# A change to a kernel

A Trainium2 kernel in raw Bass. Each change is traced through the code before it is run; then its result is given, and at the end why.

## The inputs

From the reference program:

~~~python
kernel_name = 'mk_adaln_d2_jaxref_r4_621a87'
~~~

The reference program's inputs, by name, type and shape:

~~~text
L0_attn_x: float32 [4, 1024, 256]
L0_attn_W_in: float32 [256, 1024]
L0_attn_conv_w: float32 [512, 4]
L0_attn_conv_b: float32 [512]
L0_attn_W_x: float32 [512, 33]
L0_attn_dt_w: float32 [512]
L0_attn_dt_b: float32 [512]
L0_attn_A_log: float32 [512, 16]
L0_attn_D: float32 [512]
L0_attn_W_out: float32 [512, 256]
L0_ffn_Wr: float32 [256, 8]
L0_ffn_W1: float32 [8, 256, 384]
L0_ffn_W2: float32 [8, 384, 256]
L0_ffn_W3: float32 [8, 256, 384]
L0_c: float32 [4, 256]
L0_wmod: float32 [256, 1536]
L1_attn_Wqkv: float32 [3072, 256]
L1_attn_Wo: float32 [256, 1024]
L1_ffn_gate_w: float32 [16, 256]
L1_ffn_w1: float32 [16, 256, 512]
L1_ffn_w2: float32 [16, 512, 256]
L1_c: float32 [4, 256]
L1_wmod: float32 [256, 1536]
~~~

## The kernel

This version passes the check below. Parts that the changes do not touch are left out, as marked.

~~~python
from contextlib import ExitStack
import numpy as np
import concourse.bass as bass
from concourse import mybir
ALU = mybir.AluOpType
ACT = mybir.ActivationFunctionType
F32 = mybir.dt.float32
U32, I32 = mybir.dt.uint32, mybir.dt.int32
AX_X = mybir.AxisListType.X
P = 128
B, T, E = 4, 1024, 256
TILES = B * T // P
TPB = T // P
KE = E // P
EPS_LN = 1e-5
DI, NS, DC = 512, 16, 4
MD = DI // P
CH = 512
CPB = T // CH
CT = CH // P
# ... lines 21 to 23 left out
RING_B = 2
# ... lines 25 to 27 left out
TILES0 = SLOTS0 // P
HEADS, DH = 8, 128
EXPERTS1, F1 = 16, 512
# ... lines 31 to 36 stand in the diff
class Shared:
    pass
class Semaphores:
    def __init__(self, nc, prefix):
        self.nc, self.prefix, self.taken = nc, prefix, []
    def __enter__(self):
        return self
    def __call__(self, name):
        self.taken.append(self.nc.alloc_semaphore(self.prefix + name))
        return self.taken[-1]
    def __exit__(self, *failure):
        if not any(failure):
            self.nc.clear_and_free_semaphores(self.taken)
            self.nc.all_engine_barrier()
# ... lines 51 to 57 left out
def phase_prepare(nc, d, sh):
    with ExitStack() as ctx:
        sb = lambda name, shape: ctx.enter_context(nc.sbuf_tensor(name, shape, F32))
        sem = ctx.enter_context(Semaphores(nc, "prep_"))
# ... lines 62 to 64 left out
        rows = sb("rows", [P, 2, 6, E])
# ... lines 66 to 68 left out
        c_in, wmod_in, a_in, x_in = sem("c_in"), [sem("wmod0_in"), sem("wmod1_in")], sem("a_in"), [sem(f"x{b}_in") for b in range(B)]
        small_in, c_ready, mod_done, a_exp = sem("small_in"), sem("c_ready"), sem("mod_done"), sem("a_exp")
        rows_ready, rows_out, chain = sem("rows_ready"), sem("rows_out"), sem("chain")
        ident_set, wx_set = sem("ident_set"), sem("wx_set")
        block = ctx.enter_context(nc.Block())
        @block.sync
        def _(sp):
# ... lines 76 to 95 left out
        def _(pool):
            nc.gpsimd.memset(sh.zeros[:], 0.0)
            nc.gpsimd.memset(sh.ident[:], 0.0).then_inc(ident_set, 1)
            pool.wait_ge(ident_set, 1)
            nc.gpsimd.affine_select(out=sh.ident[:], in_=sh.ident[:], compare_op=ALU.not_equal, fill=1.0, base=0,
                                    pattern=[[-1, P]], channel_multiplier=1).then_inc(ident_set, 1)
        @block.scalar
        def _(act):
            act.wait_ge(c_in, 16)
            nc.scalar.activation(c_act[:], c_t[:], ACT.Silu).then_inc(c_ready, 1)
            act.wait_ge(a_in, 16)
            nc.scalar.activation(a_log[:], a_log[:], ACT.Exp).then_inc(a_exp, 1)
        @block.tensor
        def _(pe):
            pe.wait_ge(c_ready, 1)
            for l in range(2):
                pe.wait_ge(wmod_in[l], 16)
                for n in range(3):
                    for k in range(KE):
                        last = nc.tensor.matmul(mod_ps[0:B, l, n, :], c_act[:, l, k, :], wmod[:, l, k, n * 512:(n + 1) * 512],
                                                start=(k == 0), stop=(k == KE - 1))
                last.then_inc(mod_done, 1)
        @block.vector
        def _(dve):
# ... lines 120 to 122 left out
            for l in range(2):
                dve.wait_ge(mod_done, l + 1)
                for j in range(6):
                    src = mod_ps[0:B, l, j // 2, (j % 2) * E:(j % 2 + 1) * E]
                    dst = rows[0:B, l, j, :]
# ... lines 128 to 159 left out
def load_mods(sp, d, sh, layer, part, mods_in):
    sp.dma_start(sh.mods[:], d["mod_rows"][layer, 3 * part:3 * part + 3].partition_broadcast(P)).then_inc(mods_in, 16)
def norm_rows(nc, dve, sh, half, rows, half_ready, row_ready, rows_freed):
    ring = rows.shape[1]
# ... lines 164 to 180 left out
def phase_norm_turn(nc, d, sh):
    with ExitStack() as ctx:
        sb = lambda name, shape: ctx.enter_context(nc.sbuf_tensor(f"nt_{name}", shape, F32))
        sem = ctx.enter_context(Semaphores(nc, "nt_"))
# ... lines 185 to 188 left out
        mods_in, var_ready, std_ready, chain = sem("mods_in"), sem("var_ready"), sem("std_ready"), sem("chain")
        half_ready, row_ready, turn_done, turn_copied = sem("half_ready"), sem("row_ready"), sem("turn_done"), sem("turn_copied")
        stored = [sem(f"stored{i}") for i in range(CPB)]
        block = ctx.enter_context(nc.Block())
        @block.sync
        def _(sp):
            load_mods(sp, d, sh, 0, 0, mods_in)
            with sp.Fori(0, B) as b:
                for th in range(CPB):
                    sp.wait_ge(turn_copied, b * TPB + (th + 1) * CT + 4)
                    sp.dma_start(d["h_turned"][bass.ds(b * CPB + th, 1)].rearrange("o p k t -> (o p) k t"),
                                 h_chunk[:, th]).then_inc(stored[th], 16)
            for th in range(CPB):
                sp.wait_ge(stored[th], 16 * B + 1)
        @block.scalar
        def _(act):
            act.wait_ge(var_ready, 1)
            nc.scalar.activation(sh.var[:], sh.var[:], ACT.Sqrt).then_inc(std_ready, 1)
            with act.Fori(0, B) as b:
                for j in range(TPB):
                    if j % CT == 0:
                        act.wait_ge(stored[j // CT], b * 16 + 1)
                    act.wait_ge(turn_done, b * TPB + j + 5)
                    nc.scalar.copy(h_chunk[:, j // CT, :, (j % CT) * P:(j % CT + 1) * P], turned[j % 4][:]).then_inc(turn_copied, 1)
        @block.tensor
        def _(pe):
            pe.sem_inc(turn_done, 4)
            pe.sem_inc(turn_copied, 4)
            pe.sem_inc(row_ready, 4)
            for th in range(CPB):
                pe.sem_inc(stored[th], 1)
            with pe.Fori(0, B) as b:
                for j in range(TPB):
                    pe.wait_ge(row_ready, b * TPB + j + 5)
                    pe.wait_ge(turn_copied, b * TPB + j + 1)
                    for k in range(KE):
                        last = nc.tensor.transpose(turned[j % 4][:, k, :], h_row[:, j % 4, k * P:(k + 1) * P], sh.ident[:])
                    last.then_inc(turn_done, 1)
        @block.vector
        def _(dve):
            link = link_on(dve, chain)
            finish_stats(nc, dve, link, sh, var_ready, std_ready)
            dve.wait_ge(mods_in, 16)
            norm_rows(nc, dve, sh, half, h_row, half_ready, row_ready, lambda b, j: dve.wait_ge(turn_done, b * TPB + j + 1))
# ... lines 233 to 235 left out
def phase_mamba(nc, d, sh):
    with ExitStack() as ctx:
        sb = lambda name, shape: ctx.enter_context(nc.sbuf_tensor(name, shape, F32))
        ps = lambda name, shape: ctx.enter_context(nc.psum_tensor(name, shape, F32))
        sem = ctx.enter_context(Semaphores(nc, "ss_"))
        CHUNKS, HALVES, GH = B * CPB, MD // 2, NS // 2
        HS, GS = 2 * NS, 4
        GC = HALVES * GH
        OWN = (1, 5)
        PE_GROUPS = (0, 2, 3, 1, 4, 6, 5, 7)
        OTHER = tuple(g for g in range(GH) if g not in OWN)
        NO, NV = len(OWN), len(OTHER)
        RING_DA, RING_DBX, RING_H, RING_B, RING_C = 4, 3, 6, 2, 3
# ... lines 249 to 263 left out
        y_ps = [ps(f"y_ps{i}", [P, CH]) for i in range(2)]
# ... lines 265 to 274 left out
        S = {n: sem(n) for n in names}
# ... lines 276 to 278 left out
        block = ctx.enter_context(nc.Block())
# ... lines 280 to 287 left out
            return c * GC + hf * GH + g + 1
        def hc_at(c, s):
# ... lines 290 to 296 stand in the diff
                sp.wait_ge(S["bc_copied"], c + 1)
                sp.dma_start(d["bc_rows"][c], bc_sb[0:2 * NS, :]).then_inc(S["bc_stored"], 16)
            def load_b(c, hf, g):
# ... lines 300 to 304 left out
                sp.dma_start(b_all[:, at % RING_B], d["bc_rows"][c, 2 * g:2 * g + 2].partition_broadcast(P)).then_inc(b_loaded[at % RING_B], 16)
            def load_c(c, hf, g):
# ... lines 307 to 316 left out
                sp.dma_start(c_all[:, at % RING_C], d["bc_rows"][c, NS + 2 * g:NS + 2 * g + 2].partition_broadcast(P)).then_inc(c_loaded[at % RING_C], 16)
# ... lines 318 to 321 left out
                sp.dma_start(h_in[:, p], d["h_turned"][c]).then_inc(h_loaded[p], 16)
            def fill(c, g):
# ... lines 324 to 338 stand in the diff
                    hf, g = i // GH, i % GH
                    if i == GC - 2 and c + 1 < CHUNKS:
# ... lines 341 to 354 left out
        def _(pe):
# ... lines 356 to 455 left out
        def _(act):
# ... lines 457 to 524 left out
                nc.scalar.copy(sh.x[:, tile:tile + 2, :], proj_ps[pair][:].rearrange("p (i e) -> p i e", i=2)).then_inc(S["out_added"], 1)
# ... lines 526 to 701 left out
def phase_route(nc, d, sh):
    NE = EXPERTS0
    RT = 4
    with ExitStack() as ctx:
        sb = lambda name, shape, dt=F32: ctx.enter_context(nc.sbuf_tensor(f"rt_{name}", shape, dt))
        ps = lambda name, shape: ctx.enter_context(nc.psum_tensor(f"rt_{name}", shape, F32))
        sem = ctx.enter_context(Semaphores(nc, "rt_"))
# ... lines 709 to 715 left out
        cand = sb("cand", [P, TILES, NE])
        rank = sb("rank", [P, TILES, NE])
        mask = sb("mask", [P, 2, TILES, NE])
        both = sb("both", [P, TILES, NE])
        iota_e = sb("iota_e", [P, TILES, NE])
        top = sb("top", [P, 2, TILES])
        idx = sb("idx", [P, TILES])
# ... lines 723 to 726 left out
        before = sb("before", [P, NE, TILES])
# ... lines 728 to 731 left out
        offs = sb("offs", [P, NE])
        slot = sb("slot", [P, 2, TILES])
        wsum = sb("wsum", [P, TILES])
# ... lines 735 to 745 left out
        block = ctx.enter_context(nc.Block())
        @block.sync
        def _(sp):
            load_mods(sp, d, sh, 0, 1, mods_in)
            sp.dma_start(gate_w[:], d["L0_ffn_Wr"].rearrange("(k p) n -> p k n", p=P)).then_inc(gate_in, 16)
            with sp.Fori(0, B) as b:
                for th in range(CPB):
                    sp.wait_ge(row_ready, b * TPB + (th + 1) * CT + 4)
                    sp.dma_start(h_rows[:, bass.ds(b * TPB + th * CT, CT), :], row8[:, th * CT:(th + 1) * CT, :]).then_inc(rows_copied[th], 16)
            for e in range(EXPERTS0):
                for i, name in enumerate(("L0_ffn_W1", "L0_ffn_W3")):
                    sp.dma_start(sh.w13[:, e, i], d[name][e].rearrange("(k p) f -> p k f", p=P)).then_inc(sh.e0_w_in, 16)
                sp.dma_start(sh.w2_0[:, e], d["L0_ffn_W2"][e].rearrange("(m p) f -> p m f", p=P)).then_inc(sh.e0_w_in, 16)
# ... lines 759 to 781 left out
        def _(act):
            act.wait_ge(var_ready, 1)
            nc.scalar.activation(sh.var[:], sh.var[:], ACT.Sqrt).then_inc(std_ready, 1)
            with act.Fori(0, B) as b:
                for j in range(TPB):
                    act.wait_ge(row_turned, b * TPB + j + 1 + TPB)
                    act.wait_ge(logits_done, b * TPB + j + 1)
                    nc.scalar.copy(h_tr[:, j % RT], turned[j % RT][:]).then_inc(turn_copied, 1)
                act.wait_ge(logits_done, b * TPB + TPB + RT)
                nc.scalar.copy(logits[:, bass.ds(b * TPB, TPB), :], logit_ps[:]).then_inc(logits_copied, 1)
            act.wait_ge(logits_copied, B + 1)
            act.sem_inc(score_ready, 1)
            act.wait_ge(gap_ready, 1)
            nc.scalar.activation(sh.weight[:, 1], sh.weight[:, 1], ACT.Exp).then_inc(exp_ready, 1)
# ... lines 796 to 880 left out
def phase_experts0(nc, d, sh):
    U = 4
    with ExitStack() as ctx:
        sb = lambda name, shape: ctx.enter_context(nc.sbuf_tensor(f"e0_{name}", shape, F32))
        ps = lambda name, shape: ctx.enter_context(nc.psum_tensor(f"e0_{name}", shape, F32))
        sem = ctx.enter_context(Semaphores(nc, "e0_"))
        w13, w2 = sh.w13, sh.w2_0
        xs = sb("xs", [P, U, E])
# ... lines 889 to 892 left out
        ys = sb("ys", [P, U, E])
# ... lines 894 to 897 left out
        y_ps = ps("y_ps", [P, E])
        x_in, y_out = [sem(f"x_in{i}") for i in range(U)], [sem(f"y_out{i}") for i in range(U)]
        x_turned, x_copied, h_done, silu_done, prod_done, p_turned, p_copied, y_done, y_copied = (
            sem(n) for n in "x_turned x_copied h_done silu_done prod_done p_turned p_copied y_done y_copied".split())
        block = ctx.enter_context(nc.Block())
# ... lines 903 to 912 left out
        exists = lambda j: not isinstance(j, int) or 0 <= j < TILES0
        early = lambda j, n: isinstance(j, int) and j < n
        @block.sync
        def _(sp):
# ... lines 917 to 924 left out
            def body(j, r, q):
                if exists(j + 2):
                    load(j + 2, (r + 2) % U)
                if exists(j - 2):
                    store(j - 2, (r - 2) % U)
# ... lines 930 to 937 left out
        def _(pe):
# ... lines 939 to 970 left out
            def body(j, r, q):
                hidden(j, r)
                if exists(j - 1):
                    turn_p(j - 1, (r - 1) % U)
                if exists(j + 1):
                    turn_x(j + 1, (r + 1) % U, q + (r + 1) // U)
                if exists(j - 2):
                    output(j - 2, (r - 2) % U)
# ... lines 979 to 985 left out
        def _(act):
# ... lines 987 to 1001 left out
            def body(j, r, q):
                silu(j, r)
                if exists(j + 1):
                    copy_x(j + 1, (r + 1) % U)
                if exists(j - 2):
                    copy_y(j - 2, (r - 2) % U, q - (1 if r < 2 else 0))
# ... lines 1008 to 1014 left out
        def _(dve):
            def copy_p(j, r):
                dve.wait_ge(p_turned, j + 1)
                if not early(j, 2):
                    dve.wait_ge(y_done, j - 1)
                nc.vector.tensor_copy(pt[:, r % 2], p_ps[:]).then_inc(p_copied, 1)
            def multiply(j, r):
                dve.wait_ge(silu_done, j + 1)
                if not early(j, 2):
                    dve.wait_ge(p_turned, j - 1)
                nc.vector.tensor_tensor(prod[:, r % 2], act_h[:, r % 2], g_ps[r % 2][:], ALU.mult).then_inc(prod_done, 1)
            def body(j, r, q):
                if exists(j - 1):
                    copy_p(j - 1, (r - 1) % U)
                multiply(j, r)
            tiles(dve, body)
            copy_p(TILES0 - 1, U - 1)
def phase_experts1(nc, d, sh):
    S1 = CAP1 // P
    HALF = CAP1 // 2
    with ExitStack() as ctx:
        sb = lambda name, shape: ctx.enter_context(nc.sbuf_tensor(f"e1_{name}", shape, F32))
        ps = lambda name, shape: ctx.enter_context(nc.psum_tensor(f"e1_{name}", shape, F32))
# ... lines 1038 to 1052 stand in the diff
        def experts(eng, body):
            for r in range(2):
                body(r, r, 0)
            with eng.Fori(1, EXPERTS1 // 2 - 1) as q:
                for r in range(2):
                    body(q * 2 + r, r, q)
            for r in range(2):
                body(EXPERTS1 - 2 + r, r, EXPERTS1 // 2 - 1)
        exists = lambda e: not isinstance(e, int) or e < EXPERTS1
# ... lines 1062 to 1071 stand in the diff
                one = bass.ds(e, 1)
# ... lines 1073 to 1088 stand in the diff
                if t == 0:
                    pe.wait_ge(x_in[r], q * 16 + 16)
                if not early(e, 1) or t >= 2:
                    pe.wait_ge(x_copied, e * S1 + t - 1)
# ... lines 1093 to 1095 left out
            def hidden(e, r, q):
                pe.wait_ge(x_copied, (e + 1) * S1)
                pe.wait_ge(w1_in[r], q * 16 + 16)
                for n in range(NH):
                    m, part = n // 2, n % 2
# ... lines 1101 to 1116 left out
            def body(e, r, q):
                hidden(e, r, q)
                for t in range(S1):
                    if exists(e + 1):
                        turn_x(e + 1, 1 - r, q + r, t)
                    output(e, r, q, t)
# ... lines 1123 to 1126 left out
        def _(act):
            def body(e, r, q):
                for n in range(NH):
                    m, part = n // 2, n % 2
                    act.wait_ge(h_done, e * NH + n + 1)
                    if n == 0 and not early(e, 1):
                        act.wait_ge(y_done, e * S1)
                    nc.scalar.activation(hid[:, m, part * HALF:(part + 1) * HALF], h_ps[n % 4][:], ACT.Gelu).then_inc(h_act, 1)
            experts(act, body)
        @block.vector
        def _(dve):
            def copy_x(e, r, t):
                dve.wait_ge(x_turned, e * S1 + t + 1)
# ... lines 1140 to 1198 stand in the diff
    N = HEADS * TPB
    PROJECT = (1, 2, 3, 5, 6, 7)
    PAIRS, NE = TPB // 2, EXPERTS1
    PIECES = 3 * CPB
    with ExitStack() as ctx:
        sb = lambda name, shape: ctx.enter_context(nc.sbuf_tensor(f"at_{name}", shape, F32))
        ps = lambda name, shape: ctx.enter_context(nc.psum_tensor(f"at_{name}", shape, F32))
        sem = ctx.enter_context(Semaphores(nc, "at_"))
# ... lines 1207 to 1211 left out
        tmp = sb("tmp", [P, 2, E])
        rows = sb("rows", [P, 4, E])
        hidden_pos = sb("later", [P, P])
# ... lines 1215 to 1222 left out
        r_turned = gated[:].rearrange("p j (k t) -> p j k t", k=KE)
        s_ps = [ps(f"s_ps{i}", [P, T]) for i in range(2)]
        pt_ps = [ps(f"pt_ps{i}", [P, CT, P]) for i in range(2)]
# ... lines 1226 to 1232 stand in the diff
        mask = sb("mask", [P, 2, TPB, NE])
# ... lines 1234 to 1253 stand in the diff
            with eng.Fori(1, B - 1) as b:
                body(b, False, False)
            body(B - 1, False, True)
        @block.sync
        def _(sp):
            load_mods(sp, d, sh, 1, 0, S["mods_in"])
            sp.dma_start(gate0[:], d["mod_rows"][0, 5].partition_broadcast(P)).then_inc(S["mods_in"], 16)
            sp.dma_start(mods2[:], d["mod_rows"][1, 3:5].partition_broadcast(P)).then_inc(S["route_in"], 16)
# ... lines 1262 to 1267 stand in the diff
                if i >= R:
                    pool.wait_ge(S["combined"], i - R + 1)
                for k in range(2):
                    nc.gpsimd.indirect_dma_start(out=y[:, i % R, k, :], out_offset=None, in_=d["outs0"],
                                                 in_offset=bass.IndirectOffsetOnAxis(ap=sh.slot_of[:, k, i:i + 1], axis=0)
                                                 ).then_inc(gathered[i % R], 16)
# ... lines 1274 to 1277 left out
            nc.gpsimd.affine_select(out=hidden_pos[:], in_=hidden_pos[:], compare_op=ALU.is_ge, fill=-3e38, base=0,
                                    pattern=[[-1, P]], channel_multiplier=1).then_inc(S["later_set"], 1)
# ... lines 1280 to 1282 left out
            pool.wait_ge(consts, 2)
            nc.gpsimd.affine_select(out=tri[:], in_=tri[:], compare_op=ALU.is_gt, fill=0.0, base=0, pattern=[[1, P]],
                                    channel_multiplier=-1).then_inc(consts, 1)
# ... lines 1286 to 1292 stand in the diff
                pool.wait_ge(S["slots_ready"], rb + 1)
                for j in range(TPB):
                    i = rb * TPB + j
                    for k in range(2):
                        nc.gpsimd.indirect_dma_start(out=d["slots1"], out_offset=bass.IndirectOffsetOnAxis(ap=sh.slot_of[:, k, i:i + 1], axis=0),
                                                     in_=r_rows[:, j, :], in_offset=None).then_inc(S["scattered"], 16)
# ... lines 1299 to 1313 left out
        def _(pe):
# ... lines 1315 to 1341 left out
            def count_before(rb):
                pe.wait_ge(S["masks_ready"], rb + 1)
                nc.tensor.matmul(qk_ps[:, 0:TPB * NE], tri[:], both[:], start=True, stop=True)
# ... lines 1345 to 1351 stand in the diff
                def project(h, i):
                    out = piece_bank(h, i)
# ... lines 1354 to 1442 left out
        def _(act):
# ... lines 1444 to 1502 left out
        def _(dve):
# ... lines 1504 to 1517 left out
            def variance(nb, which=""):
                at = bass.ds(nb * TPB, TPB)
                stat = lambda i: sh.stats[:, at, i]
                mean, dif, var = sh.mean[:, at], sh.dif[:, at], sh.var[:, at]
# ... lines 1522 to 1534 left out
            def invert(nb, which=""):
                at = bass.ds(nb * TPB, TPB)
                dve.wait_ge(S[f"std{which}_ready"], nb + 1)
                nc.vector.reciprocal(sh.rstd[:, at], sh.var[:, at]).then_inc(S[f"rstd{which}_ready"], 1)
            def route_row(rb, j):
                tile = rb * TPB + j
# ... lines 1541 to 1552 stand in the diff
                ins.then_inc(S["pick_chain"], 1)
                dve.wait_ge(S["pick_chain"], rb * ROUTE_OPS + link_count[0])
            over = lambda a: a.rearrange("p (t o) -> p t o", o=1).broadcast_to([P, TPB, NE])
            def pick(rb, k):
                v = nc.vector
                if k == 0:
                    link_count[0] = 0
                    dve.wait_ge(S["chances_ready"], rb * PAIRS + PAIRS)
                    linked(rb, v.tensor_scalar(chances[:], chances[:], 1.0, None, ALU.add))
                    linked(rb, v.reciprocal(chances[:], chances[:]))
                values = scores if k else chances
# ... lines 1564 to 1571 stand in the diff
                    v.tensor_tensor(both[:], mask[:, 0], mask[:, 1], ALU.add).then_inc(S["masks_ready"], 1)
            def take_ranks(rb):
# ... lines 1574 to 1583 left out
                v.tensor_tensor(rank[:], in_tile, before[:].rearrange("p e t -> p t e"), ALU.add).then_inc(S["rank_taken"], 1)
            def slots(rb):
# ... lines 1586 to 1588 left out
                for k in range(2):
                    for source, dst in ((cand, slot), (rank, valid)):
                        linked(rb, v.tensor_tensor(scores[:], mask[:, k], source[:], ALU.mult))
                        linked(rb, v.tensor_reduce(dst[:, k], scores[:], AX_X, ALU.add))
                linked(rb, v.tensor_scalar(valid[:], valid[:], float(CAP1), None, ALU.is_lt))
# ... lines 1594 to 1608 stand in the diff
                    dve.wait_ge(S["rstd_ready"], nb + 1)
                dve.wait_ge(S["row_turned"], tile + 1)
                nc.vector.scalar_tensor_tensor(out=rows[:, j % 4, :], in0=sh.x[:, tile, :], scalar=sh.mean[:, bass.ds(tile, 1)],
                                               in1=sh.mods[:, 1, nb, :], op0=ALU.subtract, op1=ALU.mult).then_inc(S["half_ready"], 1)
                dve.wait_ge(S["half_ready"], tile + 1)
                nc.vector.scalar_tensor_tensor(out=rows[:, j % 4, :], in0=rows[:, j % 4, :], scalar=sh.rstd[:, bass.ds(tile, 1)],
                                               in1=sh.mods[:, 0, nb, :], op0=ALU.mult, op1=ALU.add).then_inc(S["row_ready"], 1)
            dve.wait_ge(S["mods_in"], 32)
# ... lines 1617 to 1619 left out
            invert(0)
            for j in range(TPB):
# ... lines 1622 to 1628 stand in the diff
                    dve.wait_ge(S["qk_done"], b * (HEADS * PIECES) + h * PIECES + i + 2)
                    if i == 0 and h >= 2:
# ... lines 1631 to 1634 left out
                    else:
                        dve.wait_ge(S["pv_done"], b * N + max(h - 1, 0) * TPB + 1)
                        nc.vector.tensor_copy(v[:, h % 2, (i % 2) * CT:(i % 2 + 1) * CT, :],
                                              piece_bank(h, i).rearrange("p (t f) -> p t f", t=CT)).then_inc(S["qk_ready"], 1)
# ... lines 1639 to 1647 left out
                def normalise(n):
# ... lines 1649 to 1652 left out
                    row = probs[:, n % 3, 0:(i + 1) * P]
                    nc.vector.tensor_scalar(row, row, small[:, n % 4, 3:4], None, ALU.mult).then_inc(S["normed"], 1)
# ... lines 1655 to 1657 left out
                    nc.vector.tensor_copy(attn[:, h, i * P:(i + 1) * P], o_ps[:]).then_inc(S["attn_ready"], 1)
                for i in range(PIECES):
                    take_piece(0, i)
                for n in range(N + 4):
# ... lines 1662 to 1670 left out
                    if not first_batch:
# ... lines 1672 to 1675 left out
                        if n in R_NORM:
                            route_row(b - 1, R_NORM.index(n))
# ... lines 1678 to 1684 stand in the diff
                    if n < N:
                        maximum(n)
# ... lines 1687 to 1690 left out
                for t in range(TPB):
                    tile = b * TPB + t
                    dve.wait_ge(S["out_done"], tile + 1)
                    nc.vector.tensor_tensor(gated[:, t % 2, :], bank(t)[:, 0:E], sh.mods[:, 2, b, :], ALU.mult).then_inc(S["out_added"], 1)
                    dve.wait_ge(S["out_added"], tile + 2)
                    nc.vector.tensor_tensor(sh.x[:, tile, :], sh.x[:, tile, :], gated[:, t % 2, :], ALU.add).then_inc(S["chain"], 1)
                    dve.wait_ge(S["chain"], tile + 1)
# ... lines 1698 to 1700 left out
            invert(B - 1, "2")
            for j in range(TPB):
# ... lines 1703 to 1711 stand in the diff
        sb = lambda name, shape, dt=F32: ctx.enter_context(nc.sbuf_tensor(name, shape, dt))
        sh.x = sb("x", [P, TILES, E])
        sh.mods = sb("mods", [P, 3, B, E])
        sh.ident = sb("ident", [P, P])
        sh.stats = sb("stats", [P, TILES, 6])
        sh.mean, sh.var, sh.rstd, sh.dif = (sb(name, [P, TILES]) for name in ("mean", "var", "rstd", "dif"))
        sh.slot_of = sb("slot_of", [P, 2, TILES], U32)
        sh.weight = sb("weight", [P, 2, TILES])
# ... lines 1720 to 1726 stand in the diff
            sh.w_delta = sl("w_delta", [P, MD, P])
            sh.conv_w = sl("conv_w", [P, MD, DC])
# ... lines 1729 to 1733 left out
        sh.w_qkv = sb("w_qkv", [P, KE, HEADS, 3, DH])
        sh.att_w_in = ctx.enter_context(Semaphores(nc, "aw_"))("loaded")
        with ExitStack() as second_block:
# ... lines 1737 to 1739 left out
            sh.e0_w_in = second_block.enter_context(Semaphores(nc, "ew_"))("loaded")
            phase_route(nc, d, sh)
# ... lines 1742 to 1748 stand in the diff
    "mod_rows": [2, 6, B, E],
    "h_turned": [B * CPB, P, KE, CH],
# ... lines 1751 to 1758 stand in the diff
    arrays = {n: np.ascontiguousarray(get(n)) for n in _PLAIN}
    cs = np.stack([get("L0_c"), get("L1_c")])
# ... lines 1761 to 1768 left out
def positions():
# ... lines 1770 to 1772 left out
    return np.ascontiguousarray(np.stack([np.sin(angle), np.cos(angle)], axis=-1).reshape(T, DH).T)
def declare(nc, arrays):
# ... lines 1775 to 1781 stand in the diff
    from concourse.bass_utils import run_bass_kernel_spmd
# ... lines 1783 to 1786 stand in the diff
~~~

## The check

Each version is built for the chip and then run in the instruction-level simulator with its race detector on. The run must end, and the outputs must be finite and agree with the reference within bounds. A version can fail by a data race, a semaphore race, a deadlock, NaN or inf, wrong values, a read of memory that it has not written, or a refusal by the build. The simulator fills memory that was never written with NaN and refuses most reads of bytes that still belong to an earlier tile.

## Change 1, to the kernel above

~~~diff
--- before.py
+++ after.py
@@ -31,6 +31,8 @@
 MF1 = F1 // P
 CAP1 = int(1.25 * B * T * 2 / EXPERTS1)
 SLOTS1 = EXPERTS1 * CAP1 + P
+META, OUT_ROWS = 4, B * T + P
+ROW = E + META
 FILL0, FILL1 = TILES0 // (B * CPB), EXPERTS1 * CAP1 // P // (B * CPB)
 def token_tiles(ap):
     return ap.rearrange("b (j p) e -> p (b j) e", p=P)
@@ -290,7 +292,7 @@
             return ((c * HALVES + half_of(s)) * NV + OTHER.index(group_of(s))) * GS + s % GS
         def own_to(c, hf, g):
             return (c * HALVES + hf) * NO + OWN.index(g) + 1
-        zeros_over = lambda tiles: sh.zeros[:].rearrange("p (o e) -> p o e", o=1).broadcast_to([P, tiles, E])
+        zeros_over = lambda tiles, wide: sh.zeros[:, 0:wide].rearrange("p (o e) -> p o e", o=1).broadcast_to([P, tiles, wide])
         @block.sync
         def _(sp):
             def store_rows(c):
@@ -324,15 +326,15 @@
                 rows, n, tiles = (d["slots0"], g, 3) if g < FILL0 // 3 else (d["slots1"], g - FILL0 // 3, 2)
                 first_row = c * ((FILL0 if g < FILL0 // 3 else FILL1) * P) + n * tiles * P
                 part = rows[first_row:first_row + tiles * P, :].rearrange("(a p) e -> p a e", p=P)
-                sp.dma_start(part, zeros_over(tiles)).then_inc(S["filled"], 16)
+                sp.dma_start(part, zeros_over(tiles, rows.shape[1])).then_inc(S["filled"], 16)
             def load_w(b):
                 sp.wait_ge(S["out_done"], b * CPB * 2)
                 sp.dma_start(sh.w_out[:], d["L0_attn_W_out"].rearrange("(k p) f -> p k f", p=P)).then_inc(S["w_loaded"], 16)
             load_h(0)
             load_h(1)
             store_rows(0)
-            for rows in (d["slots1"][FILL1 * P * CHUNKS:], d["outs1"][EXPERTS1 * CAP1:]):
-                sp.dma_start(rows.rearrange("(a p) e -> p a e", p=P), zeros_over(rows.shape[0] // P)).then_inc(S["filled"], 16)
+            for rows in (d["slots1"][FILL1 * P * CHUNKS:], d["out"][B * T:]):
+                sp.dma_start(rows.rearrange("(a p) e -> p a e", p=P), zeros_over(rows.shape[0] // P, rows.shape[1])).then_inc(S["filled"], 16)
             load_b(0, 0, 0)
             for c in range(CHUNKS):
                 for i in range(GC):
@@ -1038,15 +1040,21 @@
         sem = ctx.enter_context(Semaphores(nc, "e1_"))
         w1 = sb("w1", [P, 2, KE, F1])
         w2 = sb("w2", [P, 2, MF1, E])
-        xs = sb("xs", [P, 2, S1, E])
+        xs = sb("xs", [P, 2, S1, ROW])
         xt = sb("xt", [P, KE, CAP1])
         hid = sb("hid", [P, MF1, CAP1])
         ys = sb("ys", [P, 2, S1, E])
+        gate_row = sb("gate_row", [P, 2, E])
+        expert, spare = sb("expert", [P, EXPERTS1]), sb("spare", [P, 1])
+        part, row = sb("part", [P, S1]), sb("row", [P, S1])
+        weight, later = sb("weight", [P, 2, S1]), sb("later", [P, 2, B - 1, S1])
+        row_i = ctx.enter_context(nc.sbuf_tensor("e1_row_i", [P, 2, S1], U32))
         x_ps = [ps(f"x_ps{i}", [P, KE, P]) for i in range(2)]
         h_ps = [ps(f"h_ps{i}", [P, HALF]) for i in range(4)]
         y_ps = [ps(f"y_ps{i}", [P, E]) for i in range(2)]
-        w1_in, w2_in, x_in, y_out = ([sem(f"{n}{i}") for i in range(2)] for n in ("w1_in", "w2_in", "x_in", "y_out"))
-        mods_in = sem("mods_in")
+        w1_in, w2_in, x_in = ([sem(f"{n}{i}") for i in range(2)] for n in ("w1_in", "w2_in", "x_in"))
+        mods_in, consts_ready, steps_set, meta_chain, gate_chain, rows_set, added = (
+            sem(n) for n in "mods_in consts_ready steps_set meta_chain gate_chain rows_set added".split())
         x_turned, x_copied, h_done, h_act, y_done, y_copied = (sem(n) for n in "x_turned x_copied h_done h_act y_done y_copied".split())
         block = ctx.enter_context(nc.Block())
         NH = 2 * MF1
@@ -1062,10 +1070,11 @@
         early = lambda e, n: isinstance(e, int) and e < n
         @block.sync
         def _(sp):
-            load_mods(sp, d, sh, 1, 1, mods_in)
+            sp.dma_start(sh.mods[:, 2], d["mod_rows"][1, 5].partition_broadcast(P)).then_inc(mods_in, 16)
             def load(e, r, q):
                 if not early(e, 2):
                     sp.wait_ge(x_turned, (e - 1) * S1)
+                    sp.wait_ge(rows_set, e - 1)
                 sp.dma_start(xs[:, r], d["slots1"][bass.ds(e * CAP1, CAP1), :].rearrange("(t p) f -> p t f", p=P)).then_inc(x_in[r], 16)
                 if not early(e, 2):
                     sp.wait_ge(y_done, (e - 1) * S1)
@@ -1073,16 +1082,25 @@
                 sp.dma_start(w1[:, r], d["L1_ffn_w1"][one].rearrange("o (k p) f -> p (o k) f", p=P)).then_inc(w1_in[r], 16)
                 sp.dma_start(w2[:, r], d["L1_ffn_w2"][one].rearrange("o (m p) f -> p (o m) f", p=P)).then_inc(w2_in[r], 16)
             def body(e, r, q):
-                sp.wait_ge(y_copied, (e + 1) * S1)
-                sp.dma_start(d["outs1"][bass.ds(e * CAP1, CAP1), :].rearrange("(t p) f -> p t f", p=P), ys[:, r]).then_inc(y_out[r], 16)
                 if exists(e + 2):
                     load(e + 2, r, q + 1)
             load(0, 0, 0)
             load(1, 1, 0)
             experts(sp, body)
-            for r in range(2):
-                sp.wait_ge(y_out[r], 16 * (EXPERTS1 // 2))
-            sp.wait_ge(mods_in, 16)
+        @block.gpsimd
+        def _(pool):
+            nc.gpsimd.iota(expert[:], pattern=[[1, EXPERTS1]], base=0, channel_multiplier=0,
+                           allow_small_or_imprecise_dtypes=True).then_inc(consts_ready, 1)
+            nc.gpsimd.iota(spare[:], pattern=[[0, 1]], base=B * T + 1, channel_multiplier=1,
+                           allow_small_or_imprecise_dtypes=True).then_inc(consts_ready, 1)
+            for e in range(EXPERTS1):
+                for t in range(S1):
+                    if e or t:
+                        pool.wait_ge(added, (e * S1 + t) * 16)
+                    pool.wait_ge(y_copied, e * S1 + t + 1)
+                    nc.gpsimd.indirect_dma_start(out=d["out"], out_offset=bass.IndirectOffsetOnAxis(ap=row_i[:, e % 2, t:t + 1], axis=0),
+                                                 in_=ys[:, e % 2, t, :], in_offset=None, compute_op=ALU.add).then_inc(added, 16)
+            pool.wait_ge(added, EXPERTS1 * S1 * 16)
         @block.tensor
         def _(pe):
             def turn_x(e, r, q, t):
@@ -1140,59 +1158,57 @@
                 if t == 0 and not early(e, 1):
                     dve.wait_ge(h_done, e * NH)
                 nc.vector.tensor_copy(xt[:, :, t * P:(t + 1) * P], x_ps[(r + t) % 2][:]).then_inc(x_copied, 1)
+            META_OPS = 4
+            def read_meta(e, r, q):
+                meta = lambda n: xs[:, r, :, E + n]
+                dve.wait_ge(x_in[r], q * 16 + 16)
+                if not early(e, 2):
+                    dve.wait_ge(added, (e - 1) * (S1 * 16))
+                nc.vector.tensor_scalar(part[:], meta(0), 0.0, None, ALU.is_equal).then_inc(meta_chain, 1)
+                nc.vector.scalar_tensor_tensor(out=weight[:, r], in0=meta(3), scalar=expert[:, bass.ds(e, 1)], in1=meta(1),
+                                               op0=ALU.is_equal, op1=ALU.mult).then_inc(meta_chain, 1)
+                dve.wait_ge(meta_chain, e * META_OPS + 1)
+                nc.vector.scalar_tensor_tensor(out=row[:], in0=part[:], scalar=spare[:, 0:1], in1=meta(0),
+                                               op0=ALU.mult, op1=ALU.add).then_inc(meta_chain, 1)
+                dve.wait_ge(meta_chain, e * META_OPS + 2)
+                nc.vector.tensor_tensor(weight[:, r], weight[:, r], meta(2), ALU.add).then_inc(meta_chain, 1)
+                for b in range(1, B):
+                    nc.vector.tensor_scalar(later[:, r, b - 1], meta(0), float(b * T), None, ALU.is_gt)
+                dve.wait_ge(meta_chain, e * META_OPS + 4)
+                nc.vector.tensor_scalar(row_i[:, r], row[:], -1.0, None, ALU.add).then_inc(rows_set, 1)
+            def gate_rows(e, r, t):
+                g = gate_row[:, (r + t) % 2, :]
+                if t == 0:
+                    dve.wait_ge(rows_set, e + 1)
+                if not early(e, 1) or t >= 2:
+                    dve.wait_ge(y_copied, e * S1 + t - 1)
+                for b in range(1, B):
+                    before = sh.mods[:, 2, 0, :] if b == 1 else g
+                    at = e * (S1 * (B - 1)) + t * (B - 1) + b
+                    if b > 1:
+                        dve.wait_ge(gate_chain, at - 1)
+                    nc.vector.scalar_tensor_tensor(out=g, in0=sh.mods[:, 1, b, :], scalar=later[:, r, b - 1, t:t + 1], in1=before,
+                                                   op0=ALU.mult, op1=ALU.add).then_inc(gate_chain, 1)
             def body(e, r, q):
+                if exists(e + 1):
+                    read_meta(e + 1, 1 - r, q + r)
                 for t in range(S1):
+                    gate_rows(e, r, t)
                     if exists(e + 1):
                         copy_x(e + 1, 1 - r, t)
+                    dve.wait_ge(gate_chain, e * (S1 * (B - 1)) + (t + 1) * (B - 1))
                     dve.wait_ge(y_done, e * S1 + t + 1)
-                    if t == 0 and not early(e, 2):
-                        dve.wait_ge(y_out[r], q * 16)
-                    nc.vector.tensor_copy(ys[:, r, t, :], y_ps[(r + t) % 2][:]).then_inc(y_copied, 1)
+                    nc.vector.scalar_tensor_tensor(out=ys[:, r, t, :], in0=y_ps[(r + t) % 2][:], scalar=weight[:, r, t:t + 1],
+                                                   in1=gate_row[:, (r + t) % 2, :], op0=ALU.mult, op1=ALU.mult).then_inc(y_copied, 1)
+            dve.wait_ge(mods_in, 16)
+            for b in range(1, B):
+                nc.vector.tensor_tensor(sh.mods[:, 1, b, :], sh.mods[:, 2, b, :], sh.mods[:, 2, b - 1, :], ALU.subtract).then_inc(steps_set, 1)
+            dve.wait_ge(consts_ready, 2)
+            dve.wait_ge(steps_set, B - 1)
+            read_meta(0, 0, 0)
             for t in range(S1):
                 copy_x(0, 0, t)
             experts(dve, body)
-def phase_combine(nc, d, sh):
-    R = 4
-    with ExitStack() as ctx:
-        sb = lambda name, shape: ctx.enter_context(nc.sbuf_tensor(f"cb_{name}", shape, F32))
-        sem = ctx.enter_context(Semaphores(nc, "cb_"))
-        y = sb("y", [P, R, 2, E])
-        tmp = sb("tmp", [P, 2, E])
-        gathered = [sem(f"gathered{r}") for r in range(R)]
-        x_ready, chain = sem("x_ready"), sem("chain")
-        out_stored = sem("out_stored")
-        block = ctx.enter_context(nc.Block())
-        @block.gpsimd
-        def _(pool):
-            for i in range(TILES):
-                if i >= R:
-                    pool.wait_ge(x_ready, i - R + 1)
-                for k in range(2):
-                    nc.gpsimd.indirect_dma_start(out=y[:, i % R, k, :], out_offset=None, in_=d["outs1"],
-                                                 in_offset=bass.IndirectOffsetOnAxis(ap=sh.slot_of[:, k, i:i + 1], axis=0)
-                                                 ).then_inc(gathered[i % R], 16)
-        @block.vector
-        def _(dve):
-            with dve.Fori(0, B) as b:
-                for j in range(TPB):
-                    tile, r, t = b * TPB + j, j % R, tmp[:, j % 2, :]
-                    dve.wait_ge(gathered[r], b * (32 * TPB // R) + 32 * (j // R + 1))
-                    nc.vector.tensor_scalar(t, y[:, r, 0, :], sh.weight[:, 0, bass.ds(tile, 1)], None, ALU.mult).then_inc(chain, 1)
-                    dve.wait_ge(chain, tile * 3 + 1)
-                    nc.vector.scalar_tensor_tensor(out=t, in0=y[:, r, 1, :], scalar=sh.weight[:, 1, bass.ds(tile, 1)], in1=t,
-                                                   op0=ALU.mult, op1=ALU.add).then_inc(chain, 1)
-                    dve.wait_ge(chain, tile * 3 + 2)
-                    nc.vector.tensor_tensor(t, t, sh.mods[:, 2, b, :], ALU.mult).then_inc(chain, 1)
-                    dve.wait_ge(chain, tile * 3 + 3)
-                    nc.vector.tensor_tensor(sh.x[:, tile, :], sh.x[:, tile, :], t, ALU.add).then_inc(x_ready, 1)
-        @block.sync
-        def _(sp):
-            out = token_tiles(d["out"])
-            parts = TILES // CT
-            for i in range(parts):
-                sp.wait_ge(x_ready, (i + 1) * CT)
-                sp.dma_start(out[:, i * CT:(i + 1) * CT], sh.x[:, i * CT:(i + 1) * CT]).then_inc(out_stored, 16)
-            sp.wait_ge(out_stored, 16 * parts)
 def phase_attention(nc, d, sh):
     R = 2
     SCALE = float(1.0 / np.sqrt(np.float32(DH)))
@@ -1226,7 +1242,8 @@
         o_ps = ps("o_ps", [P, P])
         qk_ps = ps("qk_ps", [P, CH])
         mods2 = sb("mods2", [P, 2, B, E])
-        r_rows = sb("r_rows", [P, TPB, E])
+        r_rows = sb("r_rows", [P, TPB, ROW])
+        token = sb("token", [P, TILES])
         gate_w = sb("gate_w", [P, KE, NE])
         tri, ones = sb("tri", [P, P]), sb("ones", [P, P])
         chances, cand, rank, both, iota_e, scores = (sb(n, [P, TPB, NE]) for n in "chances cand rank both iota_e scores".split())
@@ -1234,20 +1251,20 @@
         run_on, plus, before = (sb(n, [P, NE, TPB]) for n in "run_on plus before".split())
         so_far, offs, spare = sb("so_far", [P, NE]), sb("offs", [P, NE]), sb("spare", [P, 1])
         top, slot, valid = (sb(n, [P, 2, TPB]) for n in "top slot valid".split())
-        idx, wsum = sb("idx", [P, TPB]), sb("wsum", [P, TPB])
+        idx, wsum = sb("idx", [P, 2, TPB]), sb("wsum", [P, TPB])
         gathered = [sem(f"gathered{r}") for r in range(R)]
         names = ("route_in stats2_in stats2_chain var2_ready std2_ready rstd2_ready r_half_ready r_row_ready r_turned_done "
                  "r_turn_copied logits_done chances_ready pick_chain masks_ready ranked rank_taken consts_ready slots_ready scattered rows_left "
                  "mods_in pos_in w_o_in combine_chain combined stats_in stats_chain var_ready std_ready rstd_ready half_ready row_ready row_turned "
                  "h_copied later_set qk_done qk_ready scored masked max_taken bias_ready exp_done inverted "
-                 "normed turned0 turned1 copied0 copied1 pv_done attn_ready out_done out_added chain").split()
+                 "x_stored normed turned0 turned1 copied0 copied1 pv_done attn_ready out_done out_added chain").split()
         S = {n: sem(n) for n in names}
         block = ctx.enter_context(nc.Block())
         ADD = tuple(1 + 3 * j for j in range(TPB))
         VAR, ROOT, INVERT = ADD[-1] + 2, ADD[-1] + 4, ADD[-1] + 6
         R_NORM, R_PAIR = tuple(INVERT + 1 + 2 * j for j in range(TPB)), tuple(N // 2 + 4 * p for p in range(PAIRS))
         PICK, RANK = (R_PAIR[-1] + 2, R_PAIR[-1] + 4), N - 12
-        SLOTS = (RANK + 1, RANK + 2, RANK + 3)
+        SLOTS = (RANK, RANK + 1, RANK + 2)
         NORM, TURN, COPY = N - 11, N - 8, N - 7
         def batches(eng, body):
             body(0, True, False)
@@ -1262,6 +1279,11 @@
             sp.dma_start(gate_w[:], d["gate_wT"].rearrange("(k p) n -> p k n", p=P)).then_inc(S["route_in"], 16)
             sp.dma_start(pos[:], d["posT"]).then_inc(S["pos_in"], 16)
             sp.dma_start(w_o[:], d["woT"].rearrange("(h p) e -> p h e", p=P)).then_inc(S["w_o_in"], 16)
+            for b in range(B):
+                sp.wait_ge(S["chain"], (b + 1) * TPB)
+                rows_out = d["out"][b * T:(b + 1) * T].rearrange("(j p) e -> p j e", p=P)
+                sp.dma_start(rows_out, sh.x[:, b * TPB:(b + 1) * TPB]).then_inc(S["x_stored"], 16)
+            sp.wait_ge(S["x_stored"], 16 * B)
         @block.gpsimd
         def _(pool):
             def fetch(i):
@@ -1286,7 +1308,8 @@
             nc.gpsimd.memset(run_on[:, :, 0:1], 0.0).then_inc(consts, 1)
             nc.gpsimd.memset(ones[:], 1.0).then_inc(consts, 1)
             nc.gpsimd.memset(so_far[:], 0.0).then_inc(consts, 1)
-            for dst, pattern, base, step in ((iota_e, [[0, TPB], [1, NE]], 0, 0), (offs, [[CAP1, NE]], 0, 0), (spare, [[0, 1]], NE * CAP1, 1)):
+            for dst, pattern, base, step in ((iota_e, [[0, TPB], [1, NE]], 0, 0), (offs, [[CAP1, NE]], 0, 0), (spare, [[0, 1]], NE * CAP1, 1),
+                                             (token, [[P, TILES]], 1, 1)):
                 nc.gpsimd.iota(dst[:], pattern=pattern, base=base, channel_multiplier=step,
                                allow_small_or_imprecise_dtypes=True).then_inc(consts, 1)
             def scatter(rb):
@@ -1345,7 +1368,7 @@
                 nc.tensor.matmul(qk_ps[:, TPB * NE:2 * TPB * NE], ones[:], both[:], start=True, stop=True).then_inc(S["ranked"], 1)
             pe.sem_inc(S["rows_left"], 1)
             pe.wait_ge(S["route_in"], 32)
-            pe.wait_ge(S["consts_ready"], 9)
+            pe.wait_ge(S["consts_ready"], 10)
             for j in range(TPB):
                 turn_rows(0, j)
             def batch(b, first_batch, last_batch):
@@ -1541,12 +1564,12 @@
                 if j == 0:
                     dve.wait_ge(S["rstd2_ready"], rb + 1)
                     dve.wait_ge(S["rows_left"], rb + 1)
-                nc.vector.scalar_tensor_tensor(out=r_rows[:, j, :], in0=sh.x[:, tile, :], scalar=sh.mean[:, bass.ds(tile, 1)],
+                nc.vector.scalar_tensor_tensor(out=r_rows[:, j, 0:E], in0=sh.x[:, tile, :], scalar=sh.mean[:, bass.ds(tile, 1)],
                                                in1=mods2[:, 1, rb, :], op0=ALU.subtract, op1=ALU.mult).then_inc(S["r_half_ready"], 1)
                 dve.wait_ge(S["r_half_ready"], tile + 1)
-                nc.vector.scalar_tensor_tensor(out=r_rows[:, j, :], in0=r_rows[:, j, :], scalar=sh.rstd[:, bass.ds(tile, 1)],
+                nc.vector.scalar_tensor_tensor(out=r_rows[:, j, 0:E], in0=r_rows[:, j, 0:E], scalar=sh.rstd[:, bass.ds(tile, 1)],
                                                in1=mods2[:, 0, rb, :], op0=ALU.mult, op1=ALU.add).then_inc(S["r_row_ready"], 1)
-            ROUTE_OPS = 37
+            ROUTE_OPS = 38
             link_count = [0]
             def linked(rb, ins):
                 link_count[0] += 1
@@ -1564,8 +1587,8 @@
                 linked(rb, v.tensor_reduce(top[:, k], values[:], AX_X, ALU.max))
                 linked(rb, v.tensor_tensor(cand[:], values[:], over(top[:, k]), ALU.is_lt))
                 linked(rb, v.scalar_tensor_tensor(out=cand[:], in0=cand[:], scalar=float(NE), in1=iota_e[:], op0=ALU.mult, op1=ALU.add))
-                linked(rb, v.tensor_reduce(idx[:], cand[:], AX_X, ALU.min))
-                linked(rb, v.tensor_tensor(mask[:, k], iota_e[:], over(idx[:]), ALU.is_equal))
+                linked(rb, v.tensor_reduce(idx[:, k], cand[:], AX_X, ALU.min))
+                linked(rb, v.tensor_tensor(mask[:, k], iota_e[:], over(idx[:, k]), ALU.is_equal))
                 if k == 0:
                     linked(rb, v.scalar_tensor_tensor(out=scores[:], in0=mask[:, 0], scalar=-3e38, in1=chances[:], op0=ALU.mult, op1=ALU.add))
                 else:
@@ -1594,15 +1617,18 @@
                 linked(rb, v.scalar_tensor_tensor(out=slot[:], in0=slot[:], scalar=spare[:, 0:1], in1=valid[:], op0=ALU.subtract, op1=ALU.mult))
                 linked(rb, v.tensor_scalar(slot[:], slot[:], spare[:, 0:1], None, ALU.add))
                 v.tensor_copy(sh.slot_of[:, :, bass.ds(rb * TPB, TPB)], slot[:]).then_inc(S["slots_ready"], 1)
+                assert link_count[0] == ROUTE_OPS, link_count[0]
             def weights(rb):
                 v = nc.vector
+                meta = lambda n: r_rows[:, :, E + n]
                 linked(rb, v.tensor_tensor(wsum[:], top[:, 0], top[:, 1], ALU.add))
+                linked(rb, v.tensor_copy(meta(0), token[:, bass.ds(rb * TPB, TPB)]))
                 linked(rb, v.tensor_scalar(wsum[:], wsum[:], 1e-6, None, ALU.add))
+                linked(rb, v.tensor_copy(meta(3), idx[:, 0]))
                 linked(rb, v.reciprocal(wsum[:], wsum[:]))
-                for k in range(2):
-                    linked(rb, v.tensor_tensor(top[:, k], top[:, k], wsum[:], ALU.mult))
-                    linked(rb, v.tensor_tensor(sh.weight[:, k, bass.ds(rb * TPB, TPB)], top[:, k], valid[:, k], ALU.mult))
-                assert link_count[0] == ROUTE_OPS, link_count[0]
+                linked(rb, v.tensor_tensor(meta(2), top[:, 1], wsum[:], ALU.mult))
+                linked(rb, v.tensor_tensor(meta(1), top[:, 0], wsum[:], ALU.mult))
+                linked(rb, v.tensor_tensor(meta(1), meta(1), meta(2), ALU.subtract))
             def normalise_rows(nb, j):
                 tile = nb * TPB + j
                 if j == 0:
@@ -1622,7 +1648,7 @@
                 normalise_rows(0, j)
             dve.wait_ge(S["pos_in"], 16)
             dve.wait_ge(S["route_in"], 32)
-            dve.wait_ge(S["consts_ready"], 9)
+            dve.wait_ge(S["consts_ready"], 10)
             dve.wait_ge(S["later_set"], 2)
             def batch(b, first_batch, last_batch):
                 def take_piece(h, i):
@@ -1678,7 +1704,7 @@
                         if n in PICK:
                             pick(b - 1, PICK.index(n))
                         if n in SLOTS:
-                            (take_ranks, slots, weights)[SLOTS.index(n)](b - 1)
+                            (weights, take_ranks, slots)[SLOTS.index(n)](b - 1)
                     if not last_batch:
                         if NORM <= n < NORM + TPB:
                             normalise_rows(b + 1, n - NORM)
@@ -1703,9 +1729,9 @@
                 route_row(B - 1, j)
             pick(B - 1, 0)
             pick(B - 1, 1)
+            weights(B - 1)
             take_ranks(B - 1)
             slots(B - 1)
-            weights(B - 1)
 def program(nc, d):
     sh = Shared()
     with ExitStack() as ctx:
@@ -1720,7 +1746,7 @@
         sh.owner_i = sb("owner_i", [P, TILES0], I32)
         with ExitStack() as first_block:
             sl = lambda name, shape: first_block.enter_context(nc.sbuf_tensor(name, shape, F32))
-            sh.zeros = sl("zeros", [P, E])
+            sh.zeros = sl("zeros", [P, ROW])
             sh.w_in = sl("w_in", [P, KE, 2 * DI])
             sh.w_out = sl("w_out", [P, MD, E])
             sh.w_x = sl("w_x", [P, MD, 1 + 2 * NS])
@@ -1742,7 +1768,6 @@
             phase_experts0(nc, d, sh)
         phase_attention(nc, d, sh)
         phase_experts1(nc, d, sh)
-        phase_combine(nc, d, sh)
 _PLAIN = ["L0_attn_x", "L0_attn_W_in", "L0_attn_conv_w", "L0_attn_W_x", "L0_attn_A_log", "L0_attn_W_out", "L0_wmod", "L1_wmod",
           "L0_ffn_Wr", "L0_ffn_W1", "L0_ffn_W2", "L0_ffn_W3", "L1_ffn_w1", "L1_ffn_w2"]
 _SCRATCH = {
@@ -1751,8 +1776,7 @@
     "bc_rows": [B * CPB, 2 * NS, CH],
     "slots0": [SLOTS0, E],
     "outs0": [SLOTS0, E],
-    "slots1": [SLOTS1, E],
-    "outs1": [SLOTS1, E],
+    "slots1": [SLOTS1, ROW],
 }
 def lay_out(inputs):
     get = lambda n: np.asarray(inputs[n])
@@ -1775,7 +1799,7 @@
     d = {n: nc.dram_tensor(n, list(a.shape), F32, kind="ExternalInput").ap() for n, a in arrays.items()}
     for n, shape in _SCRATCH.items():
         d[n] = nc.dram_tensor(n, shape, F32).ap()
-    d["out"] = nc.dram_tensor("out", [B, T, E], F32, kind="ExternalOutput").ap()
+    d["out"] = nc.dram_tensor("out", [OUT_ROWS, E], F32, kind="ExternalOutput").ap()
     return d
 def kernel(**inputs):
     import concourse.bacc as bacc
@@ -1783,4 +1807,4 @@
     nc = bacc.Bacc("TRN2", target_bir_lowering=False, num_devices=1)
     arrays = lay_out(inputs)
     program(nc, declare(nc, arrays))
-    return run_bass_kernel_spmd(nc, [arrays], core_ids=[0]).results[0]["out"]
+    return run_bass_kernel_spmd(nc, [arrays], core_ids=[0]).results[0]["out"][:B * T].reshape(B, T, E)
~~~

### Trace

1. Hunks in order.
- `ROW` = 260, `OUT_ROWS` = 4224; `zeros_over` takes a width; the fills cover `slots1` (260 wide) and `out[4096:]`.
- `phase_experts1`: `xs` widens; new `gate_row`, `expert`, `spare`, `part`, `row`, `weight`, `later`, `row_i`; `y_out` goes, six semaphores arrive.
- SP loads only `mods[:, 2]`, gains a `rows_set` wait, loses the `outs1` store.
- New Pool block: two iotas, accumulating scatters into `out`, semaphore `added`.
- DVE: `read_meta`, `gate_rows`, weighted `ys` write; `phase_combine` removed.
- Attention: `r_rows` widens, `token`, `idx` per k, `x_stored`, `SLOTS` one step earlier, `consts_ready` 10, `ROUTE_OPS` 38, `weights` moved first and writing meta columns.
- `zeros`, scratch and `out` shapes; host slice.

2. Numbers: CAP1 = 640, S1 = 5, 16 experts, N = 64. FILL1 = 10, so 8 chunks fill 10240 rows of `slots1`, and the tail fill takes the last 128. The number of fill DMAs is unchanged, so `filled` counts stay. Empty slots carry meta 0.

3. Meta values. `token` = 1 + p + 128·tile, the row number plus one. `weight` = (idx0 == e)·(w0 − w1) + w1, so w0 for the first choice and w1 otherwise. `row_i` = token − 1, or for an empty slot 4097 + p − 1, in 4096..4223: in bounds and unique per partition. A token picks two different experts, so indices inside one scatter are unique, as the Trainium skill, DMA: Bandwidth & Descriptors, requires. Overflowed choices land in spare slots that no expert loads, matching the old `valid` factor. The batch test `token > b·T` is true from row b·1024 on; the telescoped differences give `mods[:, 2, batch]`.

4. `ROUTE_OPS`. Old `weights` had 3 + 4 = 7 links, the new one 8; 37 becomes 38, asserted at the new last function. `slots_ready` follows all links, so the scatter reads finished meta. ADD ends at 22, INVERT = 28, R_PAIR = 32..44, PICK = 46, 48, RANK = 52: `weights` at 52 follows both picks. `take_ranks` moves to n = 53, and PE lines depending on `rank_taken` are left out. Overwriting meta for batch rb against scatter rb−1: `route_row` waits `rows_left` ≥ rb+1 earlier in the DVE stream; PE raises it once, and its other incrementer is left out.

5. Attention store. `chain` rises once per tile; SP waits 8, 16, 24, 32, each a value DVE waits on itself, then reads `sh.x`, which later lines only read. `x_stored` ≥ 64 closes the phase before the barrier. One more iota makes `consts_ready` 10.

6. Pool scatters. Scatter i = 5e + t waits `added` ≥ 16i, so only one accumulate is in flight and each wait is a full count. It waits `y_copied` ≥ i+1. Is `row_i[:, e%2]` written by then? `gate_rows(e, r, 0)` waits `rows_set` ≥ e+1 before the `ys` writes that raise `y_copied`, which orders it. Reuse: `read_meta(e)` waits `added` ≥ (e−1)·80, all scatters of expert e−2, before `row_i[:, r]` and later `ys[:, r]` are rewritten. For e = 2, issued at the start of `body(1)`, that needs `y_copied` 5, done in `body(0)`. No cycle there.

7. SP with the `y_copied` wait gone. `load(e)` waits `x_turned` ≥ 5(e−1), `rows_set` ≥ e−1 and, for weights, `y_done` ≥ 5(e−1). For e = 2: `rows_set` 1 comes from `read_meta(0)`, whose reads of `xs[:, 0]` precede its last instruction. DVE's `read_meta(2)` waits `x_in[0]` ≥ 32, issued after `x_turned` 5 and `rows_set` 1, both early. `x_in[r]` cannot be overshot: load e+2 needs `rows_set` ≥ e+1, after DVE's wait, and `x_turned` after PE's. `y_done` ≥ 5(e−1) implies `hidden(e−2)` ran. That closes.

8. `meta_chain` inside `read_meta(e)`, base 4e. Four DVE instructions: `part` (+1), `weight` product (+2), `row` (+3), `weight` add (+4). `row` reads `part` behind the wait ≥ +1. The add reads `weight` behind ≥ +2. `row_i` reads `row` behind ≥ +4. All increments come from one in-order engine, so each value names one instruction. Write-after-read: `part` of expert e+1 overwrites what `row` of e read, behind e's wait ≥ +4. `row` of e+1 overwrites what `row_i` of e read: for e ≥ 1, `gate_rows(e, r, 0)` waits `rows_set` ≥ e+1 in `body(e)`, but `read_meta(e+1)` is issued at the start of `body(e)`, before that wait. So the question is open.

9. Following it. Order: `read_meta(0)`, five `copy_x(0)`, `body(0)`: `read_meta(1)`, then `gate_rows(0, 0, 0)` with `rows_set` ≥ 1. The instruction `tensor_scalar(row_i[:, 0], row[:], ...)` reads `row`. `read_meta(1)` writes `row` behind `meta_chain` ≥ 5, raised by the `part` instruction of expert 1, which stands later in the DVE queue than the `row_i` instruction. The Trainium skill, PSUM — Partial Sum Buffer, states that the VectorE queue is strict FIFO and that an attached increment fires at completion. A later instruction's completion is thus awaited before the overwrite. Indirect waits also exist for e ≥ 1: `added` ≥ 80(e−1) is too old, but `gate_chain` waits on later DVE work intervene. The order rests on in-order completion on one engine.

10. `later`. Its three writes carry no increment; the reader `gate_rows` waits `rows_set`, raised by the next DVE instruction. The Trainium skill, VectorE: DVE Perf Modes, warns that a same-engine read-after-write needs a semaphore or an intervening op; both are present. Overwrite of `later[:, r]` and `weight[:, r]` for e+2 sits behind `added` ≥ 80(e+1), which implies every `ys` write of expert e, itself behind `gate_chain`.

11. `gate_row`. Slot (r+t)%2 alternates with 5e+t. The wait `y_copied` ≥ 5e+t−1 frees the slot used two tiles earlier; e = 0, t = 2 waits 1. `at` runs 15e + 3t + b; b = 2, 3 wait `at−1`; the consumer waits 15e + 3(t+1). Last value 240. `mods[:, 1, 1:4]` is written behind `mods_in` and read behind `steps_set` ≥ 3; `mods[:, 1, 0]` is never read.

12. Operands. The `ys` instruction has one PSUM input. Accumulating indirect DMA is issued from Pool into DRAM. All inputs start at partition 0. `row_i` is a fp32-to-uint32 conversion of exact integers; a printed `tensor_copy` into `slot_of` converts likewise, while `tensor_scalar` with that output is new. `out` rows are all written before accumulation: 0..4095 in attention, spare rows by the fill. SBUF growth is about 2.5 KiB in experts1 and 0.3 KiB in attention; totals cannot be formed.

13. Removed `phase_combine` takes `gathered`, `x_ready`, `chain`, `out_stored`; the final `added` ≥ 1280 replaces the closing wait.

14. Weighing. No certain fault appears. The riskiest accesses are the reuse of `row`, closed by `dve.wait_ge(meta_chain, e * META_OPS + 1)`, and the `later` writes, closed by `dve.wait_ge(rows_set, e + 1)`; a reported race would arise there or in the left-out attention lines. The version is expected to pass.

Verdict before the run: it passes the check (chance of passing: 66 in 100).

### Result

The version passed the check.

## Why change 1 passed

A near version failed with a data race:

~~~text
RaceCondition: Single-core race (core 0)
READ(out) without proper synchronization with prior op WRITE(out) that updates e1_added to 64, but this READ only waited on e1_added >= 0 since its last clear or decrement (116 increments before that are not counted). Both are SDMA packets (numbered per (queue, engine) ring, over the whole run, in the order their producers registered them): prior is packet #195 on SWDGE queue 0 (qPoolDynamic) engine 9; current is packet #196 on SWDGE queue 0 (qPoolDynamic) engine 9: same ring (engine 9), but no packet from #195 up to (not including) #196 carries DMB, and a bit on the later packet itself orders [cut]
[cut]
~~~

From that version to this one (the hunks that bear on the fault; 2 others are left out):

~~~diff
--- before.py
+++ after.py
@@ -1094,12 +1094,11 @@
             nc.gpsimd.iota(spare[:], pattern=[[0, 1]], base=B * T + 1, channel_multiplier=1,
                            allow_small_or_imprecise_dtypes=True).then_inc(consts_ready, 1)
-            def body(e, r, q):
+            for e in range(EXPERTS1):
                 for t in range(S1):
-                    if t == 0 and not early(e, 1):
-                        pool.wait_ge(added, e * (S1 * 16))
+                    if e or t:
+                        pool.wait_ge(added, (e * S1 + t) * 16)
                     pool.wait_ge(y_copied, e * S1 + t + 1)
-                    nc.gpsimd.indirect_dma_start(out=d["out"], out_offset=bass.IndirectOffsetOnAxis(ap=row_i[:, r, t:t + 1], axis=0),
-                                                 in_=ys[:, r, t, :], in_offset=None, compute_op=ALU.add).then_inc(added, 16)
-            experts(pool, body)
+                    nc.gpsimd.indirect_dma_start(out=d["out"], out_offset=bass.IndirectOffsetOnAxis(ap=row_i[:, e % 2, t:t + 1], axis=0),
+                                                 in_=ys[:, e % 2, t, :], in_offset=None, compute_op=ALU.add).then_inc(added, 16)
             pool.wait_ge(added, EXPERTS1 * S1 * 16)
         @block.tensor
~~~

The most fragile place is the new Pool block, where 80 accumulating scatters read and write `d["out"]`. Empty slots map to row 4096 + p in every scatter, so two scatters of one expert can name the same spare row.

The line that holds is `pool.wait_ge(added, (e * S1 + t) * 16)`. Scatter 5e + t is issued only after every earlier one has posted its full 16, so one accumulate is in flight at a time.

The near version waited on `added` only `if t == 0 and not early(e, 1)`, so the five scatters of one expert could overlap. Its message reports a READ(out) against a prior WRITE(out) that "updates e1_added to 64", where the reader "only waited on e1_added >= 0". This is likely scatter t = 4 of expert 0 against t = 3, on a spare row. The passing line waits for 64 there.

The rule comes from the Trainium skill, DMA: Bandwidth & Descriptors: DMAs on one queue and engine are not ordered, and an accumulate beside another access to the same bytes can lose a write. The message agrees. The host slice `[:B * T]` drops the spare rows, so a collision there would likely leave the returned values intact on a chip (not run).

The trace in hindsight. Step 6 decided it: with `added` ≥ 16i "only one accumulate is in flight". It did not name the shared spare rows, and step 14 ranked `row` and `later` as riskier than this access.

Step 9 is false in "`added` ≥ 80(e−1) is too old": `read_meta(e+1)` waits `added` ≥ 80e, all scatters of expert e−1. Under in-order completion that value does cover the `row` read of expert e: those scatters follow the `ys` writes of `body(e-1)`, which stand behind the `row_i` instruction of expert e in the DVE queue. Step 4 is false in "`take_ranks` moves to n = 53": with the old `SLOTS` it already ran at `RANK + 1` = 53, and only `weights` moves, from 55 to 52.

Steps 4 (`rows_left`, `rank_taken`) and 2 (fill counts) rested partly on left-out lines; steps 9 and 10 rested on in-order VectorE completion. The pass settles these, and the `tensor_scalar` into uint32 `row_i`, for the simulator only.

To carry over. When a gather-and-combine stage becomes accumulating scatters into one DRAM tensor, list the rows that two scatters can share, padding rows for empty slots included. Check that each such scatter waits for the earlier one's full completion count.
